# A change to a kernel

A Trainium2 kernel in raw Bass for eight cores. Each change is traced through the code before it is run; then its result is given, and at the end why.

## The inputs

From the reference program:

~~~python
kernel_name = 'mk_macaron_d1_jaxref_r8_21c69f'
_drawn_inputs = setup_inputs
def setup_inputs(seed: int=0):
    np.random.seed(seed)
    _w = jnp.asarray
    def _L0_attn_setup():
        import jax, jax.numpy as jnp
        import numpy as np
        HIDDEN = 256
        HEADS = 16
        HEAD_DIM = HIDDEN // HEADS
        key = jax.random.key(seed)
        kx, kq, kk, kv, ko = jax.random.split(key, 5)
        s = 1.0 / np.sqrt(HIDDEN)
        return {'x': jax.random.normal(kx, (2, 256, HIDDEN), dtype=jnp.float32), 'Wq': jax.random.normal(kq, (HIDDEN, HIDDEN), dtype=jnp.float32) * s, 'Wk': jax.random.normal(kk, (HIDDEN, HIDDEN), dtype=jnp.float32) * s, 'Wv': jax.random.normal(kv, (HIDDEN, HIDDEN), dtype=jnp.float32) * s, 'Wo': jax.random.normal(ko, (HIDDEN, HIDDEN), dtype=jnp.float32) * s}
    _L0_attn_in = _L0_attn_setup()
    def _L0_ffn_setup():
        import jax, jax.numpy as jnp
        import numpy as np
        HID = 256
        INTER = 1024
        NEXP = 8
        TOPK = 2
        EPS = 1e-05
        def _mock_fused_moe(x, selected_experts, routing_weights, expert_weight):
            y = jnp.einsum('bsh,hd->bsd', x, expert_weight)
            scale = routing_weights.sum(axis=-1, keepdims=True)
            return y * scale
        key = jax.random.key(seed)
        ks = jax.random.split(key, 6)
        s = lambda fan_in: 1.0 / np.sqrt(fan_in)
        return {'hidden_states': jax.random.normal(ks[0], (4, 512, HID), dtype=jnp.float32), 'gate_w': jax.random.uniform(ks[1], (HID, NEXP), jnp.float32, -s(HID), s(HID)), 'up_w': jax.random.uniform(ks[2], (HID, INTER), jnp.float32, -s(HID), s(HID)), 'down_w': jax.random.uniform(ks[3], (INTER, HID), jnp.float32, -s(INTER), s(INTER)), 'expert_weight': jax.random.normal(ks[4], (HID, HID), dtype=jnp.float32), 'ln_gamma': jnp.ones((HID,), jnp.float32), 'ln_beta': jnp.zeros((HID,), jnp.float32)}
    _L0_ffn_in = _L0_ffn_setup()
    _d = {'L0_attn_x': _L0_attn_in['x'], 'L0_attn_Wq': _L0_attn_in['Wq'], 'L0_attn_Wk': _L0_attn_in['Wk'], 'L0_attn_Wv': _L0_attn_in['Wv'], 'L0_attn_Wo': _L0_attn_in['Wo'], 'L0_ffn_gate_w': _L0_ffn_in['gate_w'], 'L0_ffn_up_w': _L0_ffn_in['up_w'], 'L0_ffn_down_w': _L0_ffn_in['down_w'], 'L0_ffn_expert_weight': _L0_ffn_in['expert_weight'], 'L0_ffn_ln_gamma': _L0_ffn_in['ln_gamma'], 'L0_ffn_ln_beta': _L0_ffn_in['ln_beta']}
    _x0 = _d['L0_attn_x']
    _d['L0_attn_x'] = jax.random.normal(jax.random.fold_in(jax.random.key(seed), 1), (1, 2048, 256), dtype=_x0.dtype)
    del _x0
    return _d
def setup_inputs(seed=0):
    import zlib
    import numpy as np
    out = dict(_drawn_inputs(seed))
    spreads = {'L0_ffn_ln_gamma': (1.0, 0.2), 'L0_ffn_ln_beta': (0.0, 0.1)}
    factors = {}
    for name, (base, spread) in spreads.items():
        noise = np.random.default_rng([zlib.crc32(name.encode()), seed]).standard_normal(out[name].shape)
        drawn = base * np.exp(spread * noise) if base else spread * noise
        out[name] = jnp.asarray(drawn.astype(out[name].dtype))
    for name, factor in factors.items():
        out[name] = (out[name] * factor).astype(out[name].dtype)
    return out
~~~

## The kernel

This version passes the check below. Parts that the changes do not touch are left out, as marked.

~~~python
from contextlib import ExitStack
from concourse import mybir
F32 = mybir.dt.float32
F32R = mybir.dt.float32r
BF16 = mybir.dt.bfloat16
ALU = mybir.AluOpType
ACT = mybir.ActivationFunctionType
AX = mybir.AxisListType
CORES = 8
P = 128
S = 2048
D = 256
I = 1024
E = 8
H = 16
DH = D // H
KC = D // P
IC = I // P
CH = 512
NC = S // CH
TC = CH // P
# ... lines 22 to 30 stand in the diff
PARTS = 6 * DH
NSH = 3
NPR = 4
EPS = 1e-5
LOWEST = -3.0e38
SCALE = float(DH) ** -0.5
KB = 1024
# ... lines 38 to 57 stand in the diff
                    for j in range(G):
                        steps.append(("max", t, G * g + j, s))
# ... lines 60 to 65 left out
        for at, g in turns:
# ... lines 67 to 69 left out
    early, late = maxima(0), maxima(1)
    def feed(rows, n, kind):
        while n > 0 and rows:
            step, t, *what = rows.pop(0)
            if step != "pause":
                add((kind, *what) if step == "max" else (step, t, *what))
            n -= step in ("max", "pause")
# ... lines 77 to 94 stand in the diff
                add(("stack", c))
            add(("v", c, j))
            if upcoming and j == 1:
                statistics("a", upcoming)
        if upcoming:
            normal_rows("a", upcoming)
# ... lines 101 to 114 left out
    for c in range(NC):
        last = c == NC - 1
        for i in range(IC):
# ... lines 118 to 126 left out
            if c == 0 and i == IC - 1:
                statistics("a", c + 1)
# ... lines 129 to 138 stand in the diff
            if j:
                add(("norm", v - 1))
            if last:
                feed(early, 1, "max0")
# ... lines 143 to 165 left out
    for j in range(TC):
# ... lines 167 to 171 left out
        if j == 0:
            normal_rows("b", NC - 1)
        if j < 3:
            feed(early, 1, "max0m")
# ... lines 176 to 184 stand in the diff
    def score(n):
        nonlocal done
        for _ in range(n):
            if done < len(steps):
                add(("s", done))
            if done >= LAG:
                add(("pv", done - LAG))
                t, g, kt = steps[done - LAG]
                if kt == CORES * (t + 1) - 1:
                    add(("acc", t, g))
                elif kt == 1 and NG * t + g:
                    add(("accT", t - (g == 0), (g - 1) % NG))
                elif (t, g, kt) == (1, 0, 3):
                    add(("attT", 0))
# ... lines 199 to 209 stand in the diff
        score(1)
    feed(late, len(late), "max1")
    score(LAG)
# ... lines 213 to 231 left out
ORDER, STEPS = make_order()
def numbered(*kinds):
    found = [e for e in ORDER if e[0] in kinds]
    return {e: n for n, e in enumerate(found)}
# ... lines 236 to 257 stand in the diff
        def tiny(name, shape, dt=F32):
            nonlocal small
            size = 4 if dt == F32 else 2
            for k in shape[1:]:
                size *= k
# ... lines 263 to 271 stand in the diff
        sd = tiny("sd", [P, TC])
        rs = tiny("rs", [P, TC])
        stat2 = tiny("stat2", [P, 6])
        mv2 = tiny("mv2", [P, 2, 2])
# ... lines 276 to 280 left out
        mxp = tiny("mxp", [P, OT, H, OT])
# ... lines 282 to 296 left out
        xT = [[at(f"xT{b}{k}", 56.0625 + 8 * b + 4 * k, [P, KC, CH], F32R) for k in range(2)] for b in range(2)]
# ... lines 298 to 305 left out
        wp = [[at(f"wp{m}{k}", 118.0625 + 4 * m + 2 * k, [P, KC, D], F32R) for k in range(2)] for m in range(3)]
# ... lines 307 to 310 left out
        raw_d = at("raw_d", 148.0625, [P, IC, D], F32)
        raw_g = at("raw_g", 156.0625, [P, KC, YW], F32)
        raw_w = at("raw_w", 158.1875, [P, 3, KC, D], F32)
        hT_own = [at(f"hT_own{k}", 140.0625 + 8 * k, [P, IC, OWN], F32R) for k in range(2)]
# ... lines 315 to 322 stand in the diff
        sums = at("sums", 204.5625, [P, G, P], F32)
        att = at("att", 201.0625, [P, D], F32)
        attT = at("attT", 203.5625, [P, KC, P], F32)
        ident16 = at("ident16", 206.5625, [P, P], BF16)
        mrow = at("mrow", 206.8125, [NSH * G, P], BF16)
        ones = at("ones", 204.5625, [P - PARTS, CH], BF16)
        K = K_early + K_late
        ps = ctx.enter_context(nc.psum_tensor("ps", [P, 8, CH], F32))
        k_parts_d = nc.dram_tensor("k_parts_d", (KC, 3, P, S), BF16).ap()
        q_parts_d = nc.dram_tensor("q_parts_d", (KC, 3, P, OWN), BF16).ap()
# ... lines 333 to 358 stand in the diff
        m_loaded = sem("m_loaded")
        acc_zeroed = sem("acc_zeroed")
        qk_done, exp_done, pv_done = (sem(n) for n in ("qk_done", "exp_done", "pv_done"))
        acc_out, acc_turned, att_ready, att_turned, attT_ready = (
# ... lines 363 to 369 stand in the diff
            return P * tiles_of(c)
        def hidden(c):
            return hT_own if c == OWNC else hT
        def diagonal(e):
            t, g, kt = STEPS[e]
            return kt >= CORES * t
        SPLIT_FFN = 3 + TC
        STACK = 16 * 3 * KC
        def shared_free(event):
            n = SHARED[event]
            if not n:
                return None
# ... lines 382 to 388 stand in the diff
            if kind == "accT":
                return att_ready, NG * what[0] + what[1] + 1
            if kind == "attT":
# ... lines 392 to 395 left out
        def bank_of(event):
            return 6 + MOE_RING[event] % 2 if event in MOE_RING else 2 + UP_RING[event] % 2
        def ring_free(ring, event):
            n = ring[event]
            if n < 2:
                return None
            kind, *what = next(e for e, m in ring.items() if m == n - 2)
            if kind == "up":
                return relu_done, IC * what[0] + what[1] + 1
            if kind == "k":
                return rest_done, KC * what[0] + what[1] + 1
            if kind in ("max0", "max0m"):
                return max0_free, MAX0[(kind, *what)] + 1
            if kind == "moe":
                return moe_scaled, what[0] + 1
            if kind == "s":
# ... lines 412 to 427 stand in the diff
                             up_w.rearrange("(c p) n -> p c n", p=P)[:, :, k * half:(k + 1) * half]).then_inc(loaded, 16)
# ... lines 429 to 440 stand in the diff
            def stack(dst, first, src, repeat, done):
                r = first
                for part in range(3):
                    n = 3 - part
                    if repeat:
                        rows = src[part:part + 1].broadcast_to([n, *src.shape[1:]])
                    else:
                        rows = src[0:n].rearrange("a (d h) s -> (a d) h s", h=H)
                    sp.dma_start(dst[r:r + n * DH // KC], rows).then_inc(done, 16)
                    r += n * DH // KC
            for event in ORDER:
# ... lines 452 to 465 stand in the diff
                        if c == 0:
                            sp.wait_ge(w_hi, SPLIT_FFN + 3)
                            sp.wait_ge(w_lo, SPLIT_FFN + 3)
                        if c >= 2:
                            sp.wait_ge(y_done, NT)
# ... lines 471 to 474 left out
                    sp.wait_ge(part_l, KC * c + w + 1)
                    chunk = k_parts_d[:, :, :, c * CH:(c + 1) * CH]
                    sp.dma_start(chunk[w].rearrange("a d s -> d a s"), parts[:, w]).then_inc(parts_stored[w], 16)
                elif kind == "stack":
                    c = what[0]
# ... lines 480 to 486 stand in the diff
                    for w in range(KC):
                        sp.dma_start(tile[w].rearrange("a d s -> d a s"), q_parts[:, :, w]).then_inc(q_parts_stored, 16)
                elif kind == "q_stack":
                    t = what[0]
                    tile = q_parts_d[:, :, :, t * P:(t + 1) * P]
                    sp.wait_ge(q_parts_stored, 16 * KC * (t + 1))
# ... lines 493 to 501 left out
            for j in range(OT):
                sp.wait_ge(x_done, NT + j + 1)
                sp.dma_start(out[j * P:(j + 1) * P, :], x_own[:, j, :]).then_inc(out_stored, 16)
            sp.wait_ge(out_stored, 16 * OT)
        @block.gpsimd
        def _(gp):
            count = [0]
            def link(ins):
                count[0] += 1
                ins.then_inc(pool, 1)
                gp.wait_ge(pool, count[0])
# ... lines 513 to 521 stand in the diff
                c, j = chunk_of(v)
                gp.wait_ge(gb_ready, 2)
                nc.gpsimd.tensor_tensor(x_tile(c, j), x_tile(c, j), bet[:], ALU.add).then_inc(x_beta, 1)
            for event in ORDER:
                kind, *what = event
                if kind == "up":
                    c, i = what
                    u = IC * c + i
                    gp.wait_ge(relu_done, u + 1)
                    if u >= 2:
                        gp.wait_ge(lo_done, u - 1)
                    r = relu[:, u % 2, 0:width(c)]
# ... lines 534 to 554 stand in the diff
                    t, g = what
                    n = NG * t + g
                    gp.wait_ge(top_ready, n + 1)
                    if n:
                        gp.wait_ge(top_turned, n)
# ... lines 560 to 565 left out
        def _(act):
            def weight_hi(dst, src, loaded, n):
                act.wait_ge(loaded, n)
                nc.scalar.copy(dst, src).then_inc(w_hi, 1)
            def square(c, u):
                act.wait_ge(relu_done, u + 1)
                if u % IC == 0 and c:
                    act.wait_ge(y_done, TC * c)
# ... lines 574 to 576 left out
                nc.scalar.activation(sd[:, 0:n], mv[:, 0:n, 1], ACT.Sqrt, bias=eps_t[:, 0:1]).then_inc(sd_ready, 1)
            def turned_hi(event):
# ... lines 579 to 586 stand in the diff
            for event in ORDER:
                kind, *what = event
# ... lines 589 to 631 left out
                elif kind == "k":
# ... lines 633 to 637 left out
                    nc.scalar.copy(parts[:, n % 2, 0], ps[:, bank_of(event), :]).then_inc(part_h, 1)
                elif kind == "k2":
                    n = KC * what[0] + what[1]
                    act.wait_ge(rest_done, n + 1)
                    nc.scalar.copy(parts[:, n % 2, 1], rest[:, n % 2]).then_inc(part_m, 1)
                elif kind == "v":
                    c, j = what
                    t = TC * c + j
                    act.wait_ge(vj_done, t + 1)
# ... lines 647 to 671 stand in the diff
                    if e >= NPR:
                        act.wait_ge(pv_done, e - NPR + 1)
                    nc.scalar.activation(pr[:, e % NPR, :, q0:P], ps[:, bank_of(event), :].rearrange("p (j q) -> p j q", j=G)[:, :, q0:P],
# ... lines 675 to 691 left out
        def _(v_):
# ... lines 693 to 697 left out
            def weight_lo(dst, src, hi, n):
                v_.wait_ge(w_hi, n)
                nc.vector.tensor_tensor(dst, src, hi.bitcast(F32), ALU.subtract).then_inc(w_lo, 1)
            stats_count = [0]
            def ln_stats(part, c, j):
                if part == "b":
                    v_.wait_ge(x_done, TC * c + j + 1)
                elif c == OWNC:
                    v_.wait_ge(x2_ready, j + 1)
# ... lines 707 to 713 stand in the diff
                v_.wait_ge(stats_done, stats_count[0])
                for j in range(tiles_of(c)):
                    last = nc.vector.bn_aggr(mv[:, j], stat[:, j])
                last.then_inc(mv_ready, 1)
            def ln_rows(part, c):
# ... lines 719 to 726 left out
                for j in range(n):
                    last = nc.vector.tensor_scalar(xn[:, j], x_tile(c, j), mv[:, j, 0:1], rs[:, j:j + 1], ALU.subtract, ALU.mult)
# ... lines 729 to 740 left out
            def masked_max(scores, first, w, dst):
                return nc.vector.tensor_tensor_reduce(scores, scores, mask[:, first:first + w], 1.0, LOWEST, ALU.add, ALU.max, dst)
            nc.vector.memset(eps_t[:], EPS).then_inc(eps_ready, 1)
            for event in ORDER:
# ... lines 745 to 765 left out
                elif kind == "up":
# ... lines 767 to 777 left out
                    if c == 0 and i == 3:
                        v_.wait_ge(gb_loaded, 32)
# ... lines 780 to 789 stand in the diff
                    k = v % 2
                    v_.wait_ge(moe_done, v + 1)
                    link(nc.vector.max(top8[:], ps[:, bank_of(event), D:YW]))
                    nc.vector.tensor_tensor(route[:, k:k + 1], top8[:, 0:1], top8[:, 1:2], ALU.add).then_inc(route_ready, 1)
                elif kind == "down":
# ... lines 795 to 798 left out
                    nc.vector.tensor_tensor(y[:, k], ps[:, 4 + Y_RING[event] % 2, 0:D], moe[:, k], ALU.add).then_inc(y_summed, 1)
# ... lines 800 to 807 left out
                elif kind == "norm":
# ... lines 809 to 815 left out
                    xt = x_tile(c, j)
                    nc.vector.scalar_tensor_tensor(xt, yh[:, k], rs2[:, k:k + 1], xt, ALU.mult, ALU.add).then_inc(x_done, 1)
                elif kind == "k":
                    n = KC * what[0] + what[1]
                    v_.wait_ge(part_h, n + 1)
# ... lines 821 to 827 stand in the diff
                        v_.wait_ge(q_part_l, t)
                    nc.vector.tensor_tensor(q_rest[:], ps[:, 0, 0:KC * P].rearrange("p (k n) -> p k n", k=KC), q_parts[:, 0],
                                            ALU.subtract).then_inc(q_rest_done, 1)
                elif kind in ("max0", "max0m"):
# ... lines 832 to 838 stand in the diff
                    n = MAX1[event]
                    v_.wait_ge(max1_full, n + 1)
                    b = 2 + 2 * (n % 2)
                    scores = ps[:, b:b + 2, :].rearrange("p a n -> p (a n)")
# ... lines 843 to 849 stand in the diff
                    last = [(n, e) for e, n in (MAX1 if t else MAX0).items() if e[1] == G * g + G - 1 and e[2] == 1][0]
                    v_.wait_ge(max1_free if t else max0_free, last[0] + 1)
                    nc.vector.tensor_reduce(mcol[:, t, G * g:G * g + G], mxp[:, t, G * g:G * g + G, :], AX.X, ALU.max).then_inc(top_ready, 1)
                elif kind == "mturn":
# ... lines 854 to 857 left out
                    nc.vector.tensor_copy(mrow[:], ps[0:NSH * G, 0, 0:P]).then_inc(mrow_ready, 1)
# ... lines 859 to 861 left out
                elif kind == "accT":
# ... lines 863 to 869 left out
                    nc.vector.tensor_tensor(att[:, G * DH * g:G * DH * (g + 1)].rearrange("p (j d) -> p j d", j=G), heads[:, :, 0:DH],
                                            inv[:].rearrange("p (j a) -> p j a", a=1).broadcast_to([P, G, DH]), ALU.mult).then_inc(att_ready, 1)
# ... lines 872 to 878 stand in the diff
            def wait(what):
                if what:
                    pe.wait_ge(*what)
            def turn(event):
# ... lines 883 to 885 left out
                if bank == 0:
                    wait(shared_free(event))
                elif TURN[event] > 1:
                    pe.wait_ge(xT_lo, TURN[event] - 1)
                for j in range(OT):
                    for k in range(KC):
                        mm = nc.tensor.transpose(ps[:, bank, k * OWN + P * j:k * OWN + P * j + P], xn[:, OT * h + j, P * k:P * k + P], ident[:])
                mm.then_inc(turned, 1)
            def product(dst, lhs, rhs, chunks):
                n = 0
                for k in chunks:
                    for a, b in ((0, 0), (0, 1), (1, 0)):
                        mm = nc.tensor.matmul(dst, lhs(a, k), rhs(b, k), start=(n == 0), stop=(n == 3 * len(chunks) - 1))
                        n += 1
                return mm
            def turned_rows(c):
                n = TURN[("turn", "a", c, tiles_of(c) // OT - 1)] + 1
                pe.wait_ge(xT_hi, n)
                pe.wait_ge(xT_lo, n)
            def normed_rows(c):
                n = TURN[("turn", "b", c, 1)] + 1
                pe.wait_ge(xT_hi, n)
                pe.wait_ge(xT_lo, n)
            pe.wait_ge(consts_ready, 1)
            for event in ORDER:
# ... lines 911 to 940 left out
                elif kind in ("down0", "down"):
# ... lines 942 to 947 left out
                    for i in range(IC // 2) if kind == "down0" else range(IC // 2, IC):
# ... lines 949 to 953 left out
                        for m, (a, b) in enumerate(((0, 0), (0, 1), (1, 0))):
                            mm = nc.tensor.matmul(ps[:, 4 + Y_RING[ring] % 2, 0:D], hid[a][:, i, P * j:P * j + P], wd[b][:, i, :],
# ... lines 956 to 958 left out
                elif kind == "k":
# ... lines 960 to 962 left out
                    if (c, w) == (0, 0):
                        pe.wait_ge(w_hi, SPLIT_FFN + 3)
                        pe.wait_ge(w_lo, SPLIT_FFN + 3)
                    wait(ring_free(UP_RING, event))
                    xt = xT[c % 2]
                    product(ps[:, bank_of(event), :], lambda a, k: wp[1][a][:, k, P * w:P * w + P], lambda b, k: xt[b][:, k, :],
                            range(KC)).then_inc(pj_done, 1)
                elif kind == "v":
                    c, j = what
                    wait(ring_free(Y_RING, event))
# ... lines 973 to 991 stand in the diff
                        pe.wait_ge(q_cleared, 1)
# ... lines 993 to 996 left out
                    wait(ring_free(ring_of(event), event))
                    nc.tensor.matmul(ps[:, bank_of(event), :], Q[:, 0, h, :], K[s][:, h, :], start=True, stop=True).then_inc(max0_full, 1)
                elif kind == "max1":
                    h, s = what
                    n = MAX1[event]
                    if n == 0:
                        pe.wait_ge(q_stacked[1], STACK)
# ... lines 1004 to 1010 stand in the diff
                            pe.wait_ge(ones_loaded[c], 16)
                    if n >= 2:
                        pe.wait_ge(max1_free, n - 1)
                    for c in range(2):
                        mm = nc.tensor.matmul(ps[:, 2 + 2 * (n % 2) + c, :], Q[:, 1, h, :], K[2 * s + c][:, h, :], start=True, stop=True)
                    mm.then_inc(max1_full, 1)
                elif kind == "mturn":
# ... lines 1018 to 1024 stand in the diff
                elif kind == "s":
                    e = what[0]
                    t, g, kt = STEPS[e]
                    if kt == 0:
                        pe.wait_ge(m_loaded, 16 * (NG * t + g + 1))
# ... lines 1030 to 1040 stand in the diff
                                              Q[:, t, h, q0:P], start=not diagonal(e), stop=True,
                                              skip_group_check=diagonal(e))
                    mm.then_inc(qk_done, 1)
# ... lines 1044 to 1050 stand in the diff
                    if kt == 0 and NG * t + g:
                        pe.wait_ge(acc_out, NG * t + g)
                    for j in range(G):
                        mm = nc.tensor.matmul(ps[32 * j:32 * j + DH + 1, 1, P * g + q0:P * g + P], V[:, kt, G * g + j, :], pr[:, e % NPR, j, q0:P],
                                              start=(kt == 0), stop=(kt == CORES * (t + 1) - 1))
                    mm.then_inc(pv_done, 1)
                elif kind == "accT":
                    t, g = what
                    pe.wait_ge(acc_out, NG * t + g + 1)
                    wait(shared_free(event))
                    nc.tensor.transpose(ps[:, 0, 0:P], sums[:, g], ident[:]).then_inc(acc_turned, 1)
                elif kind == "attT":
# ... lines 1063 to 1065 left out
                    for k in range(KC):
                        mm = nc.tensor.transpose(ps[:, 0, P * k:P * k + P], att[:, P * k:P * k + P], ident[:])
                    mm.then_inc(att_turned, 1)
                elif kind == "proj":
# ... lines 1070 to 1073 left out
                    for k in range(KC):
                        mm = nc.tensor.matmul(ps[:, 0, 0:D], attT[:, k, :], wo[:, k, :], start=(k == 0), stop=(k == KC - 1))
                    mm.then_inc(proj_done, 1)
def kernel(L0_attn_x, L0_attn_Wq, L0_attn_Wk, L0_attn_Wv, L0_attn_Wo, L0_ffn_gate_w, L0_ffn_up_w, L0_ffn_down_w,
# ... lines 1078 to 1083 left out
    shared = {
# ... lines 1085 to 1089 left out
        "up_w": np.ascontiguousarray(L0_ffn_up_w),
        "down_w": np.ascontiguousarray(L0_ffn_down_w),
        "expert_w": np.ascontiguousarray(L0_ffn_expert_weight),
# ... lines 1093 to 1103 stand in the diff
    build(nc, *args, res)
    r = run_bass_kernel_spmd(nc, [{f"in_{n}": a for n, a in one.items()} for one in ins], core_ids=list(range(CORES)))
    return np.stack([r.results[k]["res"] for k in range(CORES)], axis=1).reshape(1, S, D)
~~~

## The check

Each version is built for the chip and then run in the instruction-level simulator with its race detector on. The run must end, and the outputs must be finite and agree with the reference within bounds. A version can fail by a data race, a semaphore race, a deadlock, NaN or inf, wrong values, a read of memory that it has not written, or a refusal by the build. The simulator fills memory that was never written with NaN and refuses most reads of bytes that still belong to an earlier tile.

## Change 1, to the kernel above

~~~diff
--- before.py
+++ after.py
@@ -22,9 +22,10 @@
 NT = S // P
 OWN = S // CORES
 OT = OWN // P
-QC = CH // CORES
-BLOCK = P * CORES
-BAND = P // CORES
+HALF = P * CORES
+OTHERS = CORES - 1
+TILES = HALF // P
+HOME = {(0, 0): 0, (2, 0): 1}
 G = 4
 NG = H // G
 YW = D + E
@@ -38,20 +39,23 @@
 OWNC = NC
 TURN_AFTER = 3
 TURN_B = 5
-T0_ALONE = 12
-BEFORE_T1 = 4
+T1_AFTER = H + G + TURN_AFTER + 1
 LAG = 3
 def tiles_of(c):
     return TC if c < NC else OT
-def first_key_width(t, kt):
-    return max(0, BAND * (kt - CORES * t))
+def first_query(t, kt):
+    n = kt - TILES * t
+    return 0 if n < 1 else P * (n - 1) // OTHERS // 2 * 2
+def last_query(t, kt):
+    n = kt - TILES * t
+    return P if n < 1 else (P * n - 1) // OTHERS + 1
 def make_order():
     order = []
     add = order.append
     def maxima(t):
         steps, pieces = [], 0
         turns = []
-        together = 1 if t else 2
+        together = NG if t else 2
         for first in range(0, NG, together):
             for s in range(2):
                 for g in range(first, first + together):
@@ -77,18 +81,15 @@
             while rows and rows[0][0] not in ("max", "pause"):
                 add(rows.pop(0))
     def keys_values(c, tile=None, upcoming=None):
+        if tile is not None:
+            add(("q", tile))
         for w in range(KC):
             add(("k", c, w))
             if tile is not None and w == 0:
-                add(("qp", tile))
-        if tile == OT - 1:
-            add(("qt", tile))
-            add(("qt2", tile))
+                add(("q2", tile))
         for j in range(TC):
             if j < KC:
                 add(("k2", c, j))
-            if tile is not None and tile < OT - 1 and j < 2:
-                add((("qt", "qt2")[j], tile))
             if j == 1:
                 if tile is not None:
                     add(("q_stack", tile))
@@ -129,10 +130,12 @@
                 normal_rows("a", c + 1)
             if last:
                 feed(early, 1, "max0m")
-        if c:
-            add(("own", c - 1))
         if c and not last:
-            keys_values(c - 1, 0 if c == NC - 2 else None, c + 1)
+            keys_values(c - 1, 0 if c == 1 else None, c + 1)
+        if last:
+            add(("q", OT - 1))
+            add(("q2", OT - 1))
+            add(("q_stack", OT - 1))
         for j in range(TC):
             v = TC * c + j
             add(("moe", v))
@@ -176,9 +179,8 @@
     for h in range(KC):
         add(("turn", "b", NC - 1, h))
     add(("preexp",))
-    add(("own", NC - 1))
     add(("zero",))
-    keys_values(NC - 1, OT - 1)
+    keys_values(NC - 1)
     feed(early, len(early), "max0")
     steps = [(t, g, kt) for t in range(OT) for g in range(NG) for kt in range(CORES * (t + 1))]
     done = 0
@@ -199,11 +201,10 @@
                 elif (t, g, kt) == (1, 0, 5):
                     add(("proj", 0))
             done += 1
-    score(T0_ALONE)
-    for _ in range((NG * CORES - T0_ALONE) // 2):
-        score(2)
+    t0 = NG * CORES
+    for n in range(T1_AFTER):
+        score((n + 1) * t0 // T1_AFTER - n * t0 // T1_AFTER)
         feed(late, 1, "max1")
-    feed(late, BEFORE_T1, "max1")
     for _ in range(NG * CORES):
         score(1)
         feed(late, 1, "max1")
@@ -236,22 +237,22 @@
 TURN = numbered("turn")
 LN = {e[1:3]: n for e, n in numbered("mean").items()}
 UP_RING = numbered("up", "k", "max0")
-Y_RING = numbered("down", "v", "qp")
-SHARED = {e: n for n, e in enumerate(e for e in ORDER if e[0] in ("qt", "mturn", "accT", "attT", "proj")
+Y_RING = numbered("down", "v")
+SHARED = {e: n for n, e in enumerate(e for e in ORDER if e[0] in ("q", "mturn", "accT", "attT", "proj")
                                      or e[0] == "turn" and e[3] == 0)}
 MOE_RING = numbered("moe", "max0m", "s")
 MAX0 = numbered("max0", "max0m")
 MAX1 = numbered("max1")
 MTURN = numbered("mturn")
 GROUP_END = {(t, g): n + 1 for n, (t, g, kt) in enumerate(STEPS)}
-def build(nc, x_in, core_row, wqT, wkT, wvT, woT, gate_w, up_w, down_w, expert_w, gamma, beta, out):
+def build(nc, x_in, need_col, need_row, wqT, wkT, wvT, woT, gate_w, up_w, down_w, expert_w, gamma, beta, out):
     def at(name, kb, shape, dt):
         return nc.alloc_sbuf_tensor_at(name, shape, dt, offset=16512 + int(kb * KB))
     with ExitStack() as ctx:
         def sem(name):
             return ctx.enter_context(nc.semaphore(name))
         ident = at("ident", 0, [P, P], F32)
-        mask = at("mask", 0.5, [P, BLOCK], F32)
+        mask = at("mask", 0.5, [P, HALF], F32)
         gam = at("gam", 4.5, [P, D], F32)
         bet = at("bet", 5.5, [P, D], F32)
         small = 6.5 * KB
@@ -263,9 +264,8 @@
             t = at(name, small / KB, shape, dt)
             small += -(-size // 32) * 32
             return t
-        slots = tiny("slots", [P, BAND])
-        ahead = tiny("ahead", [P, BAND], BF16)
-        row = tiny("row", [P, 1])
+        query_row = tiny("query_row", [P, 1])
+        need = tiny("need", [P, TILES])
         eps_t = tiny("eps_t", [P, 1])
         stat = tiny("stat", [P, TC, 6])
         mv = tiny("mv", [P, TC, 2])
@@ -315,8 +315,8 @@
         V = at("V", 172.0625, [P, NT, H, DH + 1], F32)
         Q = at("Q", 189.0625, [P, OT, H, P], BF16)
         x_own = at("x_own", 197.0625, [P, OT, D], F32)
-        xT_own = [at(f"xT_own{k}", 199.0625 + k, [P, KC, P], F32R) for k in range(2)]
-        q_rows = at("q_rows", 201.0625, [P, D], F32)
+        ahead = at("ahead", 199.0625, [P, TILES, P], BF16)
+        queries = at("queries", 201.0625, [P, P], F32)
         q_parts = at("q_parts", 202.0625, [P, 3, KC, P], BF16)
         q_rest = at("q_rest", 203.5625, [P, KC, P], F32)
         wo = at("wo", 52.0625, [P, KC, D], F32)
@@ -333,26 +333,26 @@
         tile_loaded = [sem(f"tile_loaded{k}") for k in range(TC)]
         x_loaded = [sem(f"x_loaded{c}") for c in range(NC)]
         wu_loaded, wu2_loaded, wd_loaded, wg_loaded = (sem(n) for n in ("wu_loaded", "wu2_loaded", "wd_loaded", "wg_loaded"))
-        wp_loaded, wo_loaded, gb_loaded, row_loaded = (sem(n) for n in ("wp_loaded", "wo_loaded", "gb_loaded", "row_loaded"))
+        wp_loaded, wo_loaded, gb_loaded, need_loaded = (sem(n) for n in ("wp_loaded", "wo_loaded", "gb_loaded", "need_loaded"))
         consts_ready, iota_ready, masks_ready = sem("consts_ready"), sem("iota_ready"), sem("masks_ready")
         w_hi, w_lo, gb_ready, eps_ready, act_own = (sem(n) for n in ("w_hi", "w_lo", "gb_ready", "eps_ready", "act_own"))
         ones_ready, v_ones, q_cleared = sem("ones_ready"), sem("v_ones"), sem("q_cleared")
         dve, pool = sem("dve"), sem("pool")
         stats_done, mv_ready, sd_ready, xn_ready = (sem(n) for n in ("stats_done", "mv_ready", "sd_ready", "xn_ready"))
-        turned, xT_hi, xT_lo, own_copied = (sem(n) for n in ("turned", "xT_hi", "xT_lo", "own_copied"))
+        turned, xT_hi, xT_lo = (sem(n) for n in ("turned", "xT_hi", "xT_lo"))
         up_done, relu_done, sq_done, hi_done, lo_done = (sem(n) for n in ("up_done", "relu_done", "sq_done", "hi_done", "lo_done"))
         moe_done, y_done, route_ready, moe_scaled, y_summed = (
             sem(n) for n in ("moe_done", "y_done", "route_ready", "moe_scaled", "y_summed"))
         mv2_ready, sd2_ready, yh_ready, x_beta, x_done = (sem(n) for n in ("mv2_ready", "sd2_ready", "yh_ready", "x_beta", "x_done"))
-        own_gathered, out_stored = sem("own_gathered"), sem("out_stored")
+        out_stored = sem("out_stored")
         pj_done, part_h, rest_done, part_m, part_l = (sem(n) for n in ("pj_done", "part_h", "rest_done", "part_m", "part_l"))
         vj_done, v_done = sem("vj_done"), sem("v_done")
         parts_stored = [sem(f"parts_stored{w}") for w in range(KC)]
         q_parts_stored = sem("q_parts_stored")
         k_stacked = [sem(f"k_stacked{c}") for c in range(NC)]
         ones_loaded = [sem(f"ones_loaded{c}") for c in range(NC)]
-        qp_done, q_rows_done, q_turned, q_part_h, q_rest_done, q_part_m, q_part_l = (
-            sem(n) for n in ("qp_done", "q_rows_done", "q_turned", "q_part_h", "q_rest_done", "q_part_m", "q_part_l"))
+        q_done, q_part_h, q_rest_done, q_part_m, q_part_l = (
+            sem(n) for n in ("q_done", "q_part_h", "q_rest_done", "q_part_m", "q_part_l"))
         q_stacked = [sem(f"q_stacked{t}") for t in range(OT)]
         max0_full, max0_free, max1_full, max1_free = (sem(n) for n in ("max0_full", "max0_free", "max1_full", "max1_free"))
         top_ready, m_parts_ready, top_turned, mrow_ready = (sem(n) for n in ("top_ready", "m_parts_ready", "top_turned", "mrow_ready"))
@@ -363,7 +363,11 @@
             sem(n) for n in ("acc_out", "acc_turned", "att_ready", "att_turned", "attT_ready"))
         proj_done, x2_ready = sem("proj_done"), sem("x2_ready")
         def x_tile(c, j):
-            return x_own[:, j] if c == OWNC else x[:, c % 2, j]
+            if c == OWNC:
+                return x_own[:, j]
+            if (c, j) in HOME:
+                return x_own[:, HOME[c, j]]
+            return x[:, c % 2, j]
         def chunk_of(v):
             return min(v // TC, OWNC), v - TC * min(v // TC, OWNC)
         def width(c):
@@ -382,7 +386,7 @@
             kind, *what = next(e for e, m in SHARED.items() if m == n - 1)
             if kind == "turn":
                 return xT_lo, TURN[(kind, *what)] + 1
-            if kind == "qt":
+            if kind == "q":
                 return q_rest_done, what[0] + 1
             if kind == "mturn":
                 return mrow_ready, MTURN[(kind, *what)] + 1
@@ -412,16 +416,17 @@
                 return exp_done, what[0] + 1
             if kind == "down":
                 return y_summed, what[0] + 1
-            if kind == "v":
-                return v_done, TC * what[0] + what[1] + 1
-            return q_rows_done, what[0] + 1
+            return v_done, TC * what[0] + what[1] + 1
         block = ctx.enter_context(nc.Block())
         @block.sync
         def _(sp):
-            def rows(c):
-                return x_in[c * CH:(c + 1) * CH, :].rearrange("(t p) d -> p t d", p=P)
+            def load_rows(c):
+                first = 1 if (c, 0) in HOME else 0
+                if first:
+                    sp.dma_start(x_tile(c, 0), x_in[c * CH:c * CH + P, :]).then_inc(x_loaded[c], 16)
+                sp.dma_start(x[:, c % 2, first:], x_in[c * CH + first * P:(c + 1) * CH, :].rearrange("(t p) d -> p t d", p=P)).then_inc(x_loaded[c], 16)
             for k in range(TC):
-                sp.dma_start(x[:, 0, k, :], x_in[k * P:(k + 1) * P, :]).then_inc(tile_loaded[k], 16)
+                sp.dma_start(x_tile(0, k), x_in[k * P:(k + 1) * P, :]).then_inc(tile_loaded[k], 16)
             half = I // 2
             for k, loaded in enumerate((wu_loaded, wu2_loaded)):
                 sp.dma_start(raw_u[:, :, k * half:(k + 1) * half],
@@ -429,12 +434,13 @@
             sp.dma_start(raw_g[:, :, 0:D], expert_w.rearrange("(c p) n -> p c n", p=P)).then_inc(wg_loaded, 16)
             sp.dma_start(raw_g[:, :, D:YW], gate_w.rearrange("(c p) n -> p c n", p=P)).then_inc(wg_loaded, 16)
             sp.dma_start(raw_d[:], down_w.rearrange("(c p) n -> p c n", p=P)).then_inc(wd_loaded, 16)
-            sp.dma_start(x[:, 1], rows(1)).then_inc(x_loaded[1], 16)
+            load_rows(1)
             sp.dma_start(gam[:], gamma.rearrange("(a d) -> a d", a=1).broadcast_to([P, D])).then_inc(gb_loaded, 16)
             sp.dma_start(bet[:], beta.rearrange("(a d) -> a d", a=1).broadcast_to([P, D])).then_inc(gb_loaded, 16)
             for m, w in enumerate((wqT, wkT, wvT)):
                 sp.dma_start(raw_w[:, m], w.rearrange("(c p) n -> p c n", p=P)).then_inc(wp_loaded, 16)
-            sp.dma_start(row[:], core_row).then_inc(row_loaded, 16)
+            sp.dma_start(need[:], need_col).then_inc(need_loaded, 16)
+            sp.dma_start(mask[:], need_row.rearrange("(a k) -> a k", a=1).broadcast_to([P, HALF])).then_inc(need_loaded, 16)
             def ones_rows(c):
                 sp.wait_ge(ones_ready, 2)
                 sp.dma_start(K[c][PARTS:P], ones[:].rearrange("r (a s) -> r a s", a=1).broadcast_to([P - PARTS, H, CH])).then_inc(ones_loaded[c], 16)
@@ -452,14 +458,9 @@
                 kind, *what = event
                 if kind == "rows" and what[0] == "b":
                     c = what[1]
-                    sp.wait_ge(x_done, TC * (c + 1))
-                    for j in range(TC):
-                        q = QC * c + BAND * j
-                        sp.dma_start(x_own[q % P:q % P + BAND, q // P, :], x[0:P:CORES, c % 2, j, :]).then_inc(own_gathered, 16)
                     if c + 2 < NC:
                         sp.wait_ge(xn_ready, LN[("b", c)] + 1)
-                        sp.wait_ge(own_gathered, 16 * TC * (c + 1))
-                        sp.dma_start(x[:, c % 2], rows(c + 2)).then_inc(x_loaded[c + 2], 16)
+                        load_rows(c + 2)
                 elif kind == "k2":
                     c, w = what
                     if w == 0:
@@ -480,7 +481,7 @@
                     for half, stored in enumerate(parts_stored):
                         sp.wait_ge(stored, 16 * (c + 1))
                         stack(K[c], half * PARTS // KC, k_parts_d[half, :, :, c * CH:(c + 1) * CH], False, k_stacked[c])
-                elif kind == "qt2":
+                elif kind == "q2":
                     t = what[0]
                     sp.wait_ge(q_part_l, t + 1)
                     tile = q_parts_d[:, :, :, t * P:(t + 1) * P]
@@ -513,9 +514,9 @@
             link(nc.gpsimd.memset(ident[:], 0.0))
             nc.gpsimd.affine_select(out=ident[:], in_=ident[:], compare_op=ALU.not_equal, fill=1.0, base=0,
                                     pattern=[[-1, P]], channel_multiplier=1).then_inc(consts_ready, 1)
-            nc.gpsimd.iota(mask[:], [[1, BLOCK]], base=0, channel_multiplier=-CORES,
+            nc.gpsimd.iota(query_row[:], [[1, 1]], base=0, channel_multiplier=1,
                            allow_small_or_imprecise_dtypes=True).then_inc(iota_ready, 1)
-            nc.gpsimd.iota(slots[:], [[-CORES, BAND]], base=0, channel_multiplier=1,
+            nc.gpsimd.iota(queries[:], [[1, P]], base=0, channel_multiplier=0,
                            allow_small_or_imprecise_dtypes=True).then_inc(iota_ready, 1)
             nc.gpsimd.memset(V[:, :, :, DH:DH + 1], 1.0).then_inc(v_ones, 1)
             def beta(v):
@@ -534,21 +535,11 @@
                     nc.gpsimd.tensor_tensor(sq[:, u % 2, 0:width(c)], r, r, ALU.mult).then_inc(sq_done, 1)
                 elif kind == "moe":
                     beta(what[0])
-                elif kind == "own":
-                    c = what[0]
-                    n = TURN[("turn", "b", c, 1)] + 1
-                    gp.wait_ge(xT_hi, n)
-                    gp.wait_ge(xT_lo, n)
-                    if c >= 2:
-                        gp.wait_ge(qp_done, 1)
-                    q = QC * (c % 2)
-                    nc.gpsimd.tensor_copy(xT_own[0][:, :, q:q + QC], xT[c % 2][0][:, :, 0:CH:CORES].bitcast(F32))
-                    nc.gpsimd.tensor_copy(xT_own[1][:, :, q:q + QC], xT[c % 2][1][:, :, 0:CH:CORES].bitcast(F32)).then_inc(own_copied, 1)
                 elif kind == "k2":
                     n = KC * what[0] + what[1]
                     gp.wait_ge(part_m, n + 1)
                     nc.gpsimd.tensor_tensor(parts[:, n % 2, 2], rest[:, n % 2], parts[:, n % 2, 1], ALU.subtract).then_inc(part_l, 1)
-                elif kind == "qt2":
+                elif kind == "q2":
                     gp.wait_ge(q_part_m, what[0] + 1)
                     nc.gpsimd.tensor_tensor(q_parts[:, 2], q_rest[:], q_parts[:, 1], ALU.subtract).then_inc(q_part_l, 1)
                 elif kind == "top":
@@ -579,8 +570,6 @@
                 c, h = event[2:]
                 n = TURN[event]
                 act.wait_ge(turned, n + 1)
-                if event[1] == "a" and 2 <= c < NC:
-                    act.wait_ge(own_copied, c - 1)
                 nc.scalar.copy(xT[c % 2][0][:, :, OWN * h:OWN * h + OWN], ps[:, event[3], :].rearrange("p (k n) -> p k n", k=KC)).then_inc(xT_hi, 1)
             act.wait_ge(eps_ready, 1)
             nc.scalar.activation(scratch[:], eps_t[:], ACT.Sqrt).then_inc(act_own, 1)
@@ -647,25 +636,19 @@
                     if t == 0:
                         act.wait_ge(v_ones, 1)
                     nc.scalar.copy(V[:, t, :, 0:DH], ps[:, 4 + Y_RING[event] % 2, 0:D].rearrange("p (h d) -> p h d", h=H)).then_inc(v_done, 1)
-                elif kind == "qp":
+                elif kind == "q":
                     t = what[0]
-                    act.wait_ge(qp_done, t + 1)
-                    if t:
-                        act.wait_ge(q_turned, t)
-                    nc.scalar.copy(q_rows[:], ps[:, 4 + Y_RING[event] % 2, 0:D]).then_inc(q_rows_done, 1)
-                elif kind == "qt":
-                    t = what[0]
-                    act.wait_ge(q_turned, t + 1)
+                    act.wait_ge(q_done, t + 1)
                     if t:
                         act.wait_ge(q_parts_stored, 16 * KC * t)
                     nc.scalar.copy(q_parts[:, 0], ps[:, 0, 0:KC * P].rearrange("p (k n) -> p k n", k=KC)).then_inc(q_part_h, 1)
-                elif kind == "qt2":
+                elif kind == "q2":
                     act.wait_ge(q_rest_done, what[0] + 1)
                     nc.scalar.copy(q_parts[:, 1], q_rest[:]).then_inc(q_part_m, 1)
                 elif kind == "s":
                     e = what[0]
                     t, g, kt = STEPS[e]
-                    q0 = first_key_width(t, kt)
+                    q0 = first_query(t, kt)
                     act.wait_ge(qk_done, e + 1)
                     if e == 0:
                         act.wait_ge(lo_done, IC * NC)
@@ -707,7 +690,7 @@
                 elif c == 0:
                     v_.wait_ge(tile_loaded[j], 16)
                 else:
-                    v_.wait_ge(x_loaded[c], 16)
+                    v_.wait_ge(x_loaded[c], 32 if (c, 0) in HOME else 16)
                 stats_count[0] += 1
                 nc.vector.bn_stats(stat[:, j], x_tile(c, j)).then_inc(stats_done, 1)
             def ln_mean(part, c):
@@ -780,10 +763,13 @@
                         nc.vector.tensor_scalar(gam[:], gam[:], 0.5, None, ALU.mult).then_inc(gb_ready, 1)
                         nc.vector.tensor_scalar(bet[:], bet[:], 0.5, None, ALU.mult).then_inc(gb_ready, 1)
                     if c == 0 and i == 5:
-                        v_.wait_ge(row_loaded, 16)
+                        v_.wait_ge(need_loaded, 32)
                         v_.wait_ge(iota_ready, 2)
-                        nc.vector.tensor_scalar(mask[:], mask[:], row[:, 0:1], LOWEST, ALU.is_gt, ALU.mult).then_inc(masks_ready, 1)
-                        nc.vector.tensor_scalar(ahead[:], slots[:], row[:, 0:1], LOWEST, ALU.is_gt, ALU.mult).then_inc(masks_ready, 1)
+                        nc.vector.tensor_scalar(mask[:], mask[:], query_row[:, 0:1], LOWEST, ALU.is_gt, ALU.mult).then_inc(masks_ready, 1)
+                        for n in range(TILES):
+                            q0, q1 = first_query(0, n), last_query(0, n)
+                            nc.vector.tensor_scalar(ahead[:, n, q0:q1], queries[:, q0:q1], need[:, n:n + 1], LOWEST,
+                                                    ALU.is_lt, ALU.mult).then_inc(masks_ready, 1)
                         nc.vector.tensor_copy(ident16[:], ident[:]).then_inc(masks_ready, 1)
                 elif kind == "moe":
                     v = what[0]
@@ -821,7 +807,7 @@
                     if n >= 2:
                         v_.wait_ge(part_l, n - 1)
                     nc.vector.tensor_tensor(rest[:, n % 2], ps[:, bank_of(event), :], parts[:, n % 2, 0], ALU.subtract).then_inc(rest_done, 1)
-                elif kind == "qt":
+                elif kind == "q":
                     t = what[0]
                     v_.wait_ge(q_part_h, t + 1)
                     if t:
@@ -832,7 +818,7 @@
                     h, s = what
                     v_.wait_ge(max0_full, MAX0[event] + 1)
                     if MAX0[event] == 0:
-                        v_.wait_ge(masks_ready, 3)
+                        v_.wait_ge(masks_ready, 2 + TILES)
                     masked_max(ps[:, bank_of(event), :], CH * s, CH, mxp[:, 0, h, s:s + 1]).then_inc(max0_free, 1)
                 elif kind == "max1":
                     h, s = what
@@ -843,7 +829,7 @@
                     if s == 0:
                         last = nc.vector.tensor_reduce(mxp[:, 1, h, 0:1], scores, AX.X, ALU.max)
                     else:
-                        last = masked_max(scores, 0, BLOCK, mxp[:, 1, h, 1:2])
+                        last = masked_max(scores, 0, HALF, mxp[:, 1, h, 1:2])
                     last.then_inc(max1_free, 1)
                 elif kind == "top":
                     t, g = what
@@ -872,7 +858,7 @@
                 elif kind == "proj":
                     t = what[0]
                     v_.wait_ge(proj_done, t + 1)
-                    v_.wait_ge(own_gathered, 16 * TC * NC)
+                    v_.wait_ge(x_done, TC * NC)
                     nc.vector.tensor_tensor(x_own[:, t], ps[:, 0, 0:D], x_own[:, t], ALU.add).then_inc(x2_ready, 1)
         @block.tensor
         def _(pe):
@@ -973,19 +959,19 @@
                     xt = xT[c % 2]
                     product(ps[:, 4 + Y_RING[event] % 2, 0:D], lambda a, k: xt[a][:, k, P * j:P * j + P], lambda b, k: wp[2][b][:, k, :],
                             range(KC)).then_inc(vj_done, 1)
-                elif kind == "qp":
+                elif kind == "q":
                     t = what[0]
-                    pe.wait_ge(own_copied, 2 * (t + 1))
-                    wait(ring_free(Y_RING, event))
-                    product(ps[:, 4 + Y_RING[event] % 2, 0:D], lambda a, k: xT_own[a][:, k, :], lambda b, k: wp[0][b][:, k, :],
-                            range(KC)).then_inc(qp_done, 1)
-                elif kind == "qt":
-                    t = what[0]
-                    pe.wait_ge(q_rows_done, t + 1)
+                    c = next(c for (c, j), home in HOME.items() if home == t)
+                    normed_rows(c)
+                    if t == 0:
+                        pe.wait_ge(w_hi, SPLIT_FFN + 3)
+                        pe.wait_ge(w_lo, SPLIT_FFN + 3)
                     wait(shared_free(event))
-                    for k in range(KC):
-                        mm = nc.tensor.transpose(ps[:, 0, P * k:P * k + P], q_rows[:, P * k:P * k + P], ident[:])
-                    mm.then_inc(q_turned, 1)
+                    xt = xT[c % 2]
+                    for w in range(KC):
+                        mm = product(ps[:, 0, P * w:P * w + P], lambda a, k: wp[0][a][:, k, P * w:P * w + P],
+                                     lambda b, k: xt[b][:, k, 0:P], range(KC))
+                    mm.then_inc(q_done, 1)
                 elif kind in ("max0", "max0m"):
                     h, s = what
                     if MAX0[event] == 0:
@@ -1004,7 +990,6 @@
                         pe.wait_ge(rest_done, KC * NC)
                         pe.wait_ge(max0_free, len(MAX0))
                         pe.wait_ge(v_done, NT)
-                        pe.wait_ge(q_rows_done, OT)
                     if (h, s) == (0, 1):
                         for c in (2, 3):
                             pe.wait_ge(k_stacked[c], STACK)
@@ -1018,7 +1003,7 @@
                     t, g = what
                     pe.wait_ge(m_parts_ready, MTURN[event] + 1)
                     if MTURN[event] == 0:
-                        pe.wait_ge(masks_ready, 3)
+                        pe.wait_ge(masks_ready, 2 + TILES)
                     wait(shared_free(event))
                     nc.tensor.matmul(ps[0:NSH * G, 0, 0:P], m_parts[:].rearrange("p a h -> p (a h)"), ident16[:],
                                      start=True, stop=True).then_inc(top_turned, 1)
@@ -1030,11 +1015,13 @@
                     if g == 0 and kt % TC == 0:
                         pe.wait_ge(ones_loaded[kt // TC], 16)
                     wait(ring_free(MOE_RING, event))
-                    q0 = first_key_width(t, kt)
+                    q0 = first_query(t, kt)
                     if diagonal(e):
-                        band = ps[:, bank_of(event), :].rearrange("p (j q) -> p j q", j=G)[:, :, q0:q0 + BAND]
-                        nc.tensor.matmul(band, ident16[:], ahead[:].rearrange("p (a q) -> p a q", a=1).broadcast_to([P, G, BAND]),
-                                         start=True, stop=False, skip_group_check=True)
+                        q1 = last_query(t, kt)
+                        band = ps[:, bank_of(event), :].rearrange("p (j q) -> p j q", j=G)[:, :, q0:q1]
+                        late = ahead[:, kt - TILES * t, q0:q1].rearrange("p (a q) -> p a q", a=1)
+                        nc.tensor.matmul(band, ident16[:], late.broadcast_to([P, G, q1 - q0]), start=True, stop=False,
+                                         skip_group_check=True)
                     for j in range(G):
                         h = G * g + j
                         mm = nc.tensor.matmul(ps[:, bank_of(event), j * P + q0:j * P + P], K[kt // TC][:, h, P * (kt % TC):P * (kt % TC) + P],
@@ -1044,7 +1031,7 @@
                 elif kind == "pv":
                     e = what[0]
                     t, g, kt = STEPS[e]
-                    q0 = first_key_width(t, kt)
+                    q0 = first_query(t, kt)
                     pe.wait_ge(exp_done, e + 1)
                     if e == 0:
                         pe.wait_ge(acc_zeroed, 1)
@@ -1093,11 +1080,17 @@
         "gamma": np.ascontiguousarray(L0_ffn_ln_gamma),
         "beta": np.ascontiguousarray(L0_ffn_ln_beta),
     }
-    x = np.asarray(L0_attn_x).reshape(OWN, CORES, D)
+    x = np.asarray(L0_attn_x).reshape(S, D)
+    first = HALF - P
     ins = []
     for r in range(CORES):
-        turn = [r] + [k for k in range(CORES) if k != r]
-        ins.append({"x": np.ascontiguousarray(x[:, turn]).reshape(S, D), "core_row": np.full((P, 1), r, np.float32), **shared})
+        own = [CORES * i + r for i in range(OWN)]
+        others = [CORES * i + k for i in range(OWN) for k in range(CORES) if k != r]
+        rows = own[:P] + others[:first] + own[P:] + others[first:]
+        need = [i for i in range(P)] + [i + (k > r) for i in range(P) for k in range(CORES) if k != r]
+        need = np.array(need, np.float32)
+        ins.append({"x": np.ascontiguousarray(x[rows]), "need_col": np.ascontiguousarray(need.reshape(TILES, P).T), "need_row": need,
+                    **shared})
     nc = bacc.Bacc("TRN2", target_bir_lowering=False, num_devices=CORES)
     args = [nc.dram_tensor(f"in_{n}", a.shape, mybir.dt.from_np(a.dtype), kind="ExternalInput").ap() for n, a in ins[0].items()]
     res = nc.dram_tensor("res", (OWN, D), F32, kind="ExternalOutput").ap()
~~~

### Trace

1. The hunks, in order.
 - Constants: `QC`, `BLOCK`, `BAND` go. `HALF`=1024, `OTHERS`=7, `TILES`=8, `HOME`={(0,0):0,(2,0):1} and `T1_AFTER`=16+4+3+1=24 arrive. `first_query`/`last_query` replace the band width, and `together` for t=1 becomes 4.
 - `keys_values`: `q` comes before `k`, `q2` after k(c,0); `qp`, `qt`, `qt2` and `own` go. Tile 0 rides with c=1, tile 1 is issued in the last chunk.
 - Rings: `Y_RING` loses `qp`; `SHARED` (bank 0) gains `q`.
 - SBUF: `ahead` at 199.0625 and `queries` at 201.0625 replace `xT_own` and `q_rows`.
 - Loads: `x_tile` sends home tiles to `x_own`; `load_rows`; `need` and `mask` arrive by DMA.
 - Mask building, q product, q copy, score bands, semaphore counts, host row order.

2. Host order. `rows` = own[:128], others[:896], own[128:], others[896:]. Tile 0 holds own queries 0..127, tiles 1..7 the others, tile 8 own 128..255, tiles 9..15 the rest. others[:896] is 128 groups of 7, positions 8i+k with i<128, so half 0 is exactly global positions 0..1023. Chunk 0 tile 0 is row 0; chunk 2 tile 0 is row 1024, which is `own[P:]`. `HOME` agrees.

3. Need values. For own key i, need=i. For key 8i+k, query 8q+r sees it when 8q+r >= 8i+k, that is q >= i + (k>r). The list has 128+896=1024 entries. `reshape(TILES, P).T` is [128,8], so need[p,n] belongs to key row n*128+p. The mask is need > query_row, with query p on the partition: correct. `ahead` is queries < need, with key on the partition and query on the free axis: correct.

4. Band limits. For n=1, keys are others 0..127, i from 0 to 127//7=18. `first_query`=0, `last_query`=127//7+1=19, so columns 0..18. Largest need is 18+1=19, which masks q<19, columns 0..18. n=7: others 768..895, first i=768//7=109, rounded down to 108; last=(895)//7+1=128, and largest need is 128, masking to column 127. n=4: first=384//7=54, last=511//7+1=74; largest need 73+1=74. Queries below q0 are hidden for all keys since need >= i >= q0. n=0: q0=0, last=P=128, need=i up to 127. Does any unmasked column beyond q1 need masking? None by these numbers.

5. Accumulation on the band. The ahead matmul with `start=True` clears bits in the whole bank over all four quadrants; then the key matmuls use `start=not diagonal(e)`=False on q0..P. Band columns have the bit set and add; the rest are clear and overwrite. The four heads use disjoint columns. The Trainium skill's PSUM page says just this. For n=0 the band is 512 columns, one bank. Even q0 keeps the bf16 slices on 4 bytes.

6. PV for kt=0: n=0 gives q0=0, all 128 columns, start=True on columns P*g+q0; later kt adds on a subset. For t=1, kt<8 gives n<1, q0=0. Fine. Earlier, groups share bank 1 with different g columns; a start clears other groups' bits, but group g finishes before g+1 starts except across t, where `acc_out` is waited for. Since each kt==0 writes all columns, nothing changes.

7. Space. ahead: 8*128*2 = 2048 bytes, 199.0625 to 201.0625. queries: 512 bytes, 201.0625 to 201.5625. q_parts starts at 202.0625. x_own ends at 199.0625. `att` at 201.0625 with 1 KiB covers to 202.0625, overlapping queries, which are last read at chunk 0 by VectorE; att is written by VectorE only after scoring has begun. Tiny area: slots 128 B, ahead 64 B, row 32 B go; query_row 32, need 32 come, so it shrinks. q_rows' old wait `q_rows_done` for max1 is removed since q no longer uses banks 4 and 5. Does max1 then read those banks safely? Y_RING holds only `v` and `down`; `v_done` >= NT closes it.

8. att over queries: both on one engine, with att_ready coming long after masks. The race detector needs VectorE-VectorE order; the write to att follows PE events which follow masks_ready on PE (`masks_ready, 2 + TILES`). Count: mask 1, eight ahead, ident16 = 10 = 2+8. All increments come from VectorE, and each wait is for the total, so closed.

9. Mask in place: DMA into mask, need_loaded 32 before VectorE, both DMAs total 32. queries and query_row: iota_ready 2, GpSimd. Does another writer precede those DMAs? mask had only the iota. Is mask's space aliased early? Its 0.5 to 4.5 KiB range is untouched. `need_row` rearranged "(a k)->a k" then broadcast [128,1024]: the same form as gamma.

10. x_own loads: DMA of tile (0,0) on `tile_loaded[0]`; (2,0) inside `load_rows(2)`, two DMAs on x_loaded[2]=32, and the wait asks 32. `(c, 0) in HOME` for c=2. For c=0, c≠2 branch. load_rows(3) gives 16. Slice x[:,0,1:] with rows 2*512+128 to 1536 is 384 rows, three tiles: matches. x[:, 0] slot 0 of chunk 0 is never written now; does anything read it? All use x_tile where printed.

11. Reload guard: previously the load waited `x_done` 4(c+1) and own_gathered. Now only `xn_ready` >= LN[("b",c)]+1. xn for b is written by VectorE after reading x_tile via ln_stats, which waits `x_done`. `xn_ready` is incremented by the last tensor_scalar over all j only: `last = ...` for n rows, and the increment line is left out. Readers of x before: bn_stats (stats_done waited), tensor_scalar rows. VectorE is strict FIFO. Writers: scalar_tensor_tensor, x_done waited per tile. GpSimd beta: precedes norm, presumably waited by norm (left out, unchanged). Chunk c=0 and 1 reload x[:,0],x[:,1]. Closed.

12. Output and proj: x_own[:,t] is read by proj add after `x_done` >= 16. Good: norm of both home tiles. Then for OWNC, x_tile(4,j)=x_own[j].

13. xT reuse. q(0) reads xT[c%2] of chunk 0, in keys_values(0,0,2) within c=1. Turn "a" of chunk 2 overwrites xT[0]. The removed `own_copied` wait guarded GpSimd reads; PE reads of q, k, v precede the turn on PE in order, with turned after: matmuls complete in program order, so turned_hi's wait covers. The lo write by VectorE comes after hi. q(1) reads xT[0] of chunk 2. Does its position in ORDER come before chunk 4's "a" turn? Yes, it is added at the end of c=3's `up` loop, where `own(2)` used to stand, with `normed_rows(2)` waiting on both copies.

14. Bank 0 round of `q`. PE: `wait(shared_free(event))`; 6 matmuls per w into columns 0..127, then 128..255, one `q_done`. The second w's start clears bits only after the first is complete, and data stays. ScalarE copies to q_parts[:,0], then VectorE waits `q_part_h` and subtracts, giving `q_rest_done`. The next bank 0 event waits `q_rest_done`, which implies both reads. For t=1 ScalarE waits q_parts_stored 32 (16*2*1), and VectorE waits `q_part_l` 1 before rewriting q_rest. The orientation is lhs wp column slice P*w, rhs xT columns 0..127, so features on partitions, as after the old transpose.

15. Cycles in order. ScalarE runs q, k(c,0), q2; VectorE q, k(c,0); GpSimd q2; SP q2 then k2 then q_stack. `q2` needs only earlier `q_rest_done`. In the last chunk q, q2, q_stack are consecutive and SP waits q_parts_stored 64. No backward edge appears.

16. Interleaving. For t=1 the 16 s=0 maxima come first, then s=1; group 0 ends at maximum 20, its turn about three later. `T1_AFTER`=24 are fed beside 32 scores (sum of the differences is 32), so mturn(1,0) should precede score 32. Group 1 ends at 24, its turn near 27, needed after eight more feeds, by which time 32 are fed. The turn code itself is left out. First s=1 event is still (0,1), so the `(2,3)` waits still precede their readers. T0_ALONE's removal only brings max1 earlier on PE; it still waits rest_done, max0_free and v_done before banks 2..5.

17. Early use of 197.0625 to 201.5625. x_own, ahead and queries are now written near the start; whether an early buffer shares those bytes is not decided by the printed lines (declarations partly left out). Printed neighbours do not overlap: V ends at 189.0625, Q at 197.0625, raw_w at 164.1875.

18. Operands. iota [P,1] and [P,P] on GpSimd into SBUF, tensor_scalar with an fp32 pointer and bf16 output, -3e38 finite in bf16; identity times finite values gives no NaN.

19. Weighing. No printed line yields a fault. The riskiest access is the reload of x without the old x_done and gather waits, closed by `sp.wait_ge(xn_ready, LN[("b", c)] + 1)`; next is the deferred mturn for t=1, closed by 24 feeds. The forecast is a pass, with left-out placement lines as the residual doubt.

Verdict before the run: it passes the check (chance of passing: 79 in 100).

### Result

The version passed the check. It also gave the right result on a Trainium2 chip.

## Why change 1 passed

A near version failed with a semaphore race:

~~~text
SemaphoreRace: DVE (I-1572) waits for semaphore $106 x_loaded2 >= 16, which can be met by SP (I-141) (incremented it to 16) and also by SP (I-142) (incremented it to 32): on hardware the wait may pass after either.
~~~

From that version to this one:

~~~diff
--- before.py
+++ after.py
@@ -40,6 +40,5 @@
 TURN_AFTER = 3
 TURN_B = 5
-T0_ALONE = 12
-BEFORE_T1 = 4
+T1_AFTER = H + G + TURN_AFTER + 1
 LAG = 3
 def tiles_of(c):
@@ -203,9 +202,8 @@
                     add(("proj", 0))
             done += 1
-    score(T0_ALONE)
-    for _ in range((NG * CORES - T0_ALONE) // 2):
-        score(2)
+    t0 = NG * CORES
+    for n in range(T1_AFTER):
+        score((n + 1) * t0 // T1_AFTER - n * t0 // T1_AFTER)
         feed(late, 1, "max1")
-    feed(late, BEFORE_T1, "max1")
     for _ in range(NG * CORES):
         score(1)
@@ -693,5 +691,5 @@
                     v_.wait_ge(tile_loaded[j], 16)
                 else:
-                    v_.wait_ge(x_loaded[c], 16)
+                    v_.wait_ge(x_loaded[c], 32 if (c, 0) in HOME else 16)
                 stats_count[0] += 1
                 nc.vector.bn_stats(stat[:, j], x_tile(c, j)).then_inc(stats_done, 1)
~~~

The place most easily broken is the split load of chunk 2. `load_rows` issues two DMAs for a chunk whose tile 0 is in `HOME`: one to `x_tile(c, 0)` in `x_own`, one to `x[:, c % 2, first:]`. Both end in `.then_inc(x_loaded[c], 16)`, so `x_loaded[2]` reaches 32. `ln_stats` now has `v_.wait_ge(x_loaded[c], 32 if (c, 0) in HOME else 16)`, and `HOME={(0, 0): 0, (2, 0): 1}` gives 32 for chunk 2 and 16 for chunks 1 and 3.

The near version kept `v_.wait_ge(x_loaded[c], 16)`. Its message names exactly that: DVE waits for `x_loaded2 >= 16`, which SP's I-141 (to 16) or I-142 (to 32) can meet. The deciding rule is the message's. The Trainium skill's DMA page supports it: with two DMAs in flight on one semaphore, only the full count shows that the data has landed, so `bn_stats` could have read a tile still being loaded.

The reload of `x` lost its `x_done` and `own_gathered` waits; `sp.wait_ge(xn_ready, LN[("b", c)] + 1)` now carries that order. The near version differs also in the `T1_AFTER` schedule, which its message does not concern.

The trace in hindsight. The forecast was right. Step 10 decided it: two increments of 16, a wait for 32.

Step 7's byte counts are false: `BAND` was `P // CORES`, 16, so `slots` took 64 B and the old `ahead` 32 B, not 128 and 64. The area still shrinks, from 128 B to 64 B for these tiles.

Step 6's "except across t" is false: `STEPS` runs the groups one after another across t as well, and `pe.wait_ge(acc_out, NG * t + g)` stands before every group but the first. Its conclusion holds.

Step 10's "All use x_tile where printed" holds for the reads, which is what it asked; `load_rows` writes `x[:, c % 2, first:]` directly.

Step 16's "First s=1 event is still (0,1)" holds from the loop. Its "its turn about three later" rests on `TURN_AFTER` and left-out turn code.

Step 11 rests on the left-out `xn_ready` increment and the norm's wait ("presumably waited by norm"). Step 17 leaves early sharing of the new `x_own`, `ahead` and `queries` bytes open. The pass settles these for the simulator's run; the chip gave the right result too.

To carry over. When one DMA load is split into two that increment the same semaphore, check that every wait on it asks for the sum, for exactly the chunks that are split, unless the second increment is ordered after the wait or after the first increment and the wait guards only the first part.
